# A change to a kernel

A Trainium2 kernel in Tile. Each change is traced through the code before it is run; then its result is given, and at the end why.

## The inputs

From the reference program:

~~~python
kernel_name = 'mk_cond_seq_d4_seqx_r2_1ec00c'
~~~

The reference program's inputs, by name, type and shape:

~~~text
x: float32 [8, 512, 512]
condB_dt: float32 [8]
itok_B_34_63: int32 [8]
fside_Bx16xSxS_0: float32 [8, 16, 512, 512]
itok_B_0_7: int32 [8]
condB_safetyscore: float32 [8]
mask_Bx1xSxS_bk0: bool [8, 1, 512, 512]
L0_cond_A_grid: float32 [2, 512, 512]
L0_cond_B_grid: float32 [3, 512, 512]
L1_cond_W_ada: float32 [512, 1024]
L1_cond_b_ada: float32 [1024]
L1_cond_Wq: float32 [512, 512]
L1_cond_bq: float32 [512]
L1_cond_Wk: float32 [512, 512]
L1_cond_bk: float32 [512]
L1_cond_Wv: float32 [512, 512]
L1_cond_bv: float32 [512]
L1_cond_Wo: float32 [512, 512]
L1_cond_bo: float32 [512]
L1_cond_W1: float32 [512, 2048]
L1_cond_b1: float32 [2048]
L1_cond_W2: float32 [2048, 512]
L1_cond_b2: float32 [512]
L1_cond_g2: float32 [512]
L1_cond_beta2: float32 [512]
L2_cond_Wi: float32 [8, 512, 2048]
L2_cond_bi: float32 [8, 2048]
L2_cond_Wo: float32 [8, 2048, 512]
L2_cond_bo: float32 [8, 512]
L2_cond_gamma: float32 [8, 512]
L2_cond_beta: float32 [8, 512]
L3_cond_U: float32 [512, 32]
L3_cond_V: float32 [512, 32]
L3_cond_safety_bias: float32 [512]
L3_cond_gate_w1: float32 [128, 512]
L3_cond_gate_b1: float32 [128]
L3_cond_gate_w2: float32 [1, 128]
L3_cond_gate_b2: float32 [1]
L3_cond_resp_w: float32 [512, 32]
L3_cond_resp_b: float32 [512]
~~~

## The kernel

This version passes the check below. Parts that the changes do not touch are left out, as marked.

~~~python
import math
from contextlib import ExitStack
import numpy as np
import concourse.bass as bass
import concourse.tile as tile
from concourse import mybir
from concourse.masks import make_identity
from concourse._compat import with_exitstack
F32 = mybir.dt.float32
BF16 = mybir.dt.bfloat16
I32 = mybir.dt.int32
U8 = mybir.dt.uint8
# ... lines 13 to 16 left out
NB = 8
S = 512
D = 512
P = 128
# ... lines 21 to 37 left out
    xp = ctx.enter_context(tc.tile_pool(name="xp", bufs=1))
# ... lines 39 to 49 left out
        return xp.tile([P, R, D], F32, name=f"x{b}", tag=f"x{b % 4}", bufs=1)
# ... lines 51 to 73 left out
        xp.tile([P, KC, D], F32, name=f"wada{h}", tag=f"x{2 + h}", bufs=1) for h in range(2)
# ... lines 75 to 197 left out
):
# ... lines 199 to 206 left out
    with ExitStack() as ctx:
        cp = ctx.enter_context(tc.tile_pool(name="coef", bufs=1))
        gp = ctx.enter_context(tc.tile_pool(name="edge", bufs=1))
# ... lines 210 to 222 left out
        N = n * len(blocks)
# ... lines 224 to 230 left out
        with tc.tile_pool(name="raw", bufs=1) as rp:
# ... lines 232 to 336 left out
        ):
            coefs[m] = dram.tile([S + 2 * o, D], F32, name=f"coef_{m}")
            pin(
                nc.gpsimd.dma_start(
                    coefs[m][o : o + S, :].rearrange("(p r) j -> p r j", r=R), w
# ... lines 342 to 345 left out
            if m in "qg":
                pin(nc.gpsimd.dma_start(coefs[m][S + 1 : S + 2, :], w[P - 1 : P, R - 1, :]))
# ... lines 348 to 397 left out
        pp = gp.tile([N, 3, W], F32, name="pp")
        tt(pp, ec[:, 0:3, C], fe[:, 0:3, C], ALU.mult)
        stt(pp, te, -0.5, pp, ALU.mult, ALU.add)
# ... lines 401 to 403 left out
        stt(se, pp[:, 0, :], 3.0, pp[:, 2, :], ALU.mult, ALU.add)
        stt(se, pp[:, 1, :], -4.0, se, ALU.mult, ALU.add)
# ... lines 406 to 473 left out
):
    nc = tc.nc
    with ExitStack() as ctx:
        wp = ctx.enter_context(tc.tile_pool(name="aw", bufs=1, reuse_waits="tile"))
        pp = ctx.enter_context(tc.tile_pool(name="ap", bufs=2, reuse_waits="tile"))
        ps = ctx.enter_context(tc.tile_pool(name="a_ps", bufs=1, space=PSUM, reuse_waits="tile"))
# ... lines 480 to 492 left out
        def mask_in(b, r):
            mu = pp.tile([P, S], U8, name=f"mu_{b}_{r}", tag="mu", bufs=2)
            pin(nc.sync.dma_start(mu, a["mask"][b, 0].rearrange("(p r) k -> r p k", r=R)[r]))
            mask[b, r] = mu
        def mask_out(b, r):
            m = pp.tile([P, S], BF16, name=f"mk_{b}_{r}", tag=f"mk{r}", bufs=1)
            pin(nc.scalar.activation(m, mask[b, r], AF.Copy, scale=NEG))
            mask[b, r] = m
        def x1_in(b, c):
# ... lines 502 to 505 left out
            if c % 2 == 0:
                x1t[b] = io.tile([P, 2, S], F32, name=f"x1_{b}_{c}", tag="x1", bufs=2)
# ... lines 508 to 532 left out
        def q_block(b, c, tag="m"):
            pr = ps.tile([P, S], F32, name=f"pq_{b}_{c}", tag=tag)
# ... lines 535 to 539 left out
            t = pp.tile([P, S], F32, name=f"qt_{b}_{c}", tag="qt")
# ... lines 541 to 547 left out
        def k_block(b, c, tag="m"):
            pr = ps.tile([P, S], F32, name=f"pk_{b}_{c}", tag=tag)
# ... lines 550 to 554 left out
            t = pp.tile([P, S], F32, name=f"kt_{b}_{c}", tag="kt")
# ... lines 556 to 584 left out
        def coef(n, key, p):
            if key == "e":
                t = xt[n][:, 2 * p : 2 * p + 2, :]
            else:
                tag, bufs = ("gq", 2) if key == "q" else ("gc", 3)
                t = pp.tile([P, 2, D], F32, name=f"g{key}_{n}_{p}", tag=tag, bufs=bufs)
            rows, o = grid["coefs"][key], 2 * p
            if key == "g":
                rows = rows[2 : S + 2, :]
            elif key == "q" and p == 2:
                rows, o = rows[2 : S + 2, :], 2
            else:
                rows = rows[0:S, :]
            pin(nc.sync.dma_start(t, rows.rearrange("(p r) j -> p r j", r=R)[:, o : o + 2, :]))
            gs[n, key, p] = t
        def grid_f(n):
            f = pp.tile([P, R + 2, D], F32, name=f"gf_{n}", tag="gf", bufs=1)
# ... lines 602 to 763 left out
        def head_turn(c):
            if c % 2 == 0:
                head["hT"] = io.tile([P, 2, S], F32, name=f"hT0_{c}", tag="x1", bufs=2)
# ... lines 767 to 769 left out
                tp(tr[:, r, :], h0[r][:, c * P : (c + 1) * P])
            pin(
                nc.vector.tensor_scalar(
                    hT0[c], tr.rearrange("f r p -> f (r p)"), g2[:, 0, c : c + 1],
                    g2[:, 1, c : c + 1], ALU.mult, ALU.add,
                )
            )
        def grid_early(j):
            grid_sums(1, j)
            grid_loads(1, j)
        def halves(b):
            for g in (
                q_block(b, 1), k_block(b, 1), o_block(b - 1, 0), q_block(b, 2), k_block(b, 2),
                o_block(b - 1, 1), q_block(b, 3), k_block(b, 3), o_block(b - 1, 2),
                o_block(b - 1, 3),
            ):
                next(g)
                yield
                for _ in g:
                    pass
                yield
        def fill(b, t):
            n = b + 1
            jobs = []
            if b and t == 0:
                jobs.append(v_block(b, 3))
            if b == 0:
                if t == 0:
                    homes = (("m", 1), ("tr", 2), ("tr", 2), ("ctx", 1))
                    for m in range(4):
                        jobs.append(v_block(0, m, *homes[m]))
                        if m == 0:
                            jobs.append(grid_early(2) for _ in range(1))
                        jobs.append(grid_early(j) for j in (m + 3,))
                    jobs.append(grid_early(7) for _ in range(1))
                    jobs.append(mask_out(0, r) for r in (2, 3))
                elif t == 1:
                    jobs.append(add_bv() for _ in range(1))
                elif t in (2, 3, 4, 7):
                    jobs.append(x1_back(0, (2, 3, 4, 7).index(t)) for _ in range(1))
            if n == NB:
                if t == 0:
                    head["fill"] = halves(b)
                jobs.append(
                    next(head["fill"], None)
                    for _ in range((0, 2, 2, 1, 2, 1, 2, 1, 2, 1, 2, 2, 2, 0, 0, 0)[t])
                )
            elif t in (at_q := (1 if b else 0, 5, 8)):
                jobs.append(q_block(b, at_q.index(t) + 1))
            elif t in (at_k := (2 if b else 1, 6, 9)):
                jobs.append(k_block(b, at_k.index(t) + 1))
            elif t in (3, 4, 7, 10):
                if b:
                    jobs.append(o_block(b - 1, (3, 4, 7, 10).index(t)))
            elif t == 11:
                jobs.append(q_block(n, 0))
            elif t == 13:
                jobs.append(k_block(n, 0))
            elif t >= 12:
                jobs.append(v_block(n, (12, 14, 15).index(t)))
            if n < NB:
                if t in (9, 10):
                    jobs.append(x1_in(n, c) for c in (2 * t - 18, 2 * t - 17))
                if t in (12, 13, 14, 15):
                    jobs.append(x1_back(n, t - 12) for _ in range(1))
                if t >= 12:
                    jobs.append(mask_out(n, t - 12) for _ in range(1))
                if 11 <= t < 15:
                    jobs.append(mask_in(n, t - 11) for _ in range(1))
            elif t == 8:
                jobs.append(head_stats() for _ in range(1))
            elif t in (10, 11):
                jobs.append(head_norm(r) for r in (2 * t - 20, 2 * t - 19))
            elif t in (13, 14, 15):
                jobs.append(head_turn(t - 13) for _ in range(1))
            for j in jobs:
                yield from j
        bias, ss, sums = {}, {}, {}
        pts, ctxs = {}, {}
        pin(nc.gpsimd.tensor_scalar_mul(bqk[:, 0, :], bqk[:, 0, :], QSCALE))
# ... lines 850 to 856 stand in the diff
                        a["bias"][b, 2 * hp : 2 * hp + 2].rearrange("h (p r) k -> r p h k", r=R)[r],
                    )
                )
                bias[b, c, r, u] = bt
        def add_mask(b, c, r):
            for u in range(2):
                bt = bias[b, c, r, u]
                pin(
                    nc.gpsimd.tensor_tensor(
                        bt, bt, mask[b, r][:, None, :].to_broadcast([P, 2, S]), ALU.add
                    )
                )
        def scores(b, c, r):
            for i in range(4):
                s = ps.tile([P, S], F32, name=f"s_{b}_{c}_{r}_{i}", tag=f"s{i}")
                o = i * HD
                mm(
                    s, qs[b, c][o : o + HD, r * P : (r + 1) * P], ks[b, c][o : o + HD, :],
                    True, True,
                )
                ss[i] = s
            if r == 0:
                sums[b, c] = pp.tile([P, 4, R], F32, name=f"sums_{b}_{c}", tag="sums", bufs=3)
        def softmax(b, c, r, u):
            bt = bias[b, c, r, u]
            for i in range(2):
                h = 2 * u + i
                mn = small.tile([P, 1], F32, name=f"mn_{b}_{c}_{r}_{h}", tag=f"mn{h}")
                pin(
                    nc.vector.tensor_tensor_reduce(
                        bt[:, i, :], ss[h], bt[:, i, :], -1.0, 3.0e38, ALU.add, ALU.min, mn
                    )
                )
                pin(
                    nc.scalar.activation(
                        bt[:, i, :], bt[:, i, :], AF.Exp, bias=mn, scale=-1.0,
                        accum_out=sums[b, c][:, h, r : r + 1],
                    )
                )
        def turned(b, c, r, u):
            bt = bias.pop((b, c, r, u))
            for i in range(2):
                h = 2 * u + i
                if r % 2 == 0:
                    pts[b, c, r // 2, h] = pp.tile(
                        [P, KC, 2, P], F32, name=f"pt_{b}_{c}_{r}_{h}", tag=f"pt{h}", bufs=1
                    )
                pt = pts[b, c, r // 2, h]
                tr = ps.tile([P, KC, P], F32, name=f"tr_{b}_{c}_{r}_{h}", tag="tr", bufs=2)
                for k in range(KC):
                    tp(tr[:, k, :], bt[:, i, k * P : (k + 1) * P])
                t = 4 * c + r
                if b == NB - 1:
                    early = ()
                else:
                    early = range(16)
                if i == 0 and not (u == 0 and t in early) and not (b == 0 and t in (*range(1, 8), 11)):
                    pin(nc.vector.tensor_copy(pt[:, :, r % 2, :], tr))
                else:
                    pin(nc.scalar.copy(pt[:, :, r % 2, :], tr))
        def values(b, c, g):
            if g == 0:
                ctxs[b, c] = ps.tile([P, R, P], F32, name=f"ctx_{b}_{c}", tag="ctx")
            cx = ctxs[b, c]
            p4 = [pts.pop((b, c, g, i)) for i in range(4)]
            for k in range(KC):
                for i in range(4):
                    h = 4 * c + i
                    mm(
                        cx[i * HD : (i + 1) * HD, 2 * g : 2 * g + 2, :],
                        vs[b, k][:, h * HD : (h + 1) * HD], p4[i][:, k, :, :],
                        k == 0, k == KC - 1,
                    )
        rd = [dram.tile([P, RK], F32, name=f"rd_{i}") for i in range(2)]
        def inverse(b, c):
            rs = pp.tile([P, 2, NH], F32, name=f"rs_{b}_{c}", tag="rs", bufs=2)
            sm = sums.pop((b, c)).rearrange("p h r -> p (h r)")
            pin(nc.vector.reciprocal(rs, sm[:, None, :].to_broadcast([P, 2, NH])))
            rt = pp.tile([P, 2 * NH], F32, name=f"rt_{b}_{c}", tag="rt", bufs=2)
            pin(nc.vector.transpose(rt, rs.rearrange("p u x -> p (u x)")))
            d = rd[c % 2]
            pin(nc.sync.dma_start(d, rt))
            rbs = sums["b", b, c] = pp.tile([P, S], F32, name=f"rbs_{b}_{c}", tag="rbs", bufs=1)
            rows = d.rearrange("(a u h r) j -> u h a (r j)", u=2, h=4, r=R)[0]
            for h in range(4):
                pin(
                    nc.sync.dma_start(
                        rbs[h * HD : (h + 1) * HD, :].rearrange("d (a x) -> d a x", x=P),
                        rows[h : h + 1].to_broadcast([HD, P // RK, P]),
                    )
                )
        def divide(b, c):
            rbs = sums.pop(("b", b, c))
            tag, bufs = (("gq", 2), ("gc", 3))[c // 2] if b == NB - 1 else ("ct", 6)
            ct = pp.tile([P, S], F32, name=f"ct_{b}_{c}", tag=tag, bufs=bufs)
            pin(
                nc.vector.tensor_tensor(
                    ct.rearrange("f (r a j) -> f r a j", r=R, j=RK),
                    ctxs.pop((b, c)).rearrange("f r (a j) -> f r a j", j=RK),
                    rbs.rearrange("f (a r j) -> f r a j", r=R, j=RK), ALU.mult,
                )
            )
            cts[b, c] = ct
        def drain(jobs):
            for _ in jobs:
                pass
        held = []
        units = [(b, c, r) for b in range(NB) for c in range(KC) for r in range(R)]
        n = len(units)
        mask_in(0, 0)
        grid_loads(1, -2)
        load_bias(*units[0])
        grid_loads(1, -1)
        load_w("Wv")
        mask_in(0, 1)
        load_bias(*units[1])
        load_w("Wo")
        for c in range(KC):
            x1_in(0, c)
        grid_early(0)
        mask_out(0, 0)
        pin(nc.scalar.copy(bvr, bvc[:, :, None].to_broadcast([P, KC, P])))
        add_mask(*units[0])
        drain(q_block(0, 0))
        grid_early(1)
        drain(k_block(0, 0, "ctx"))
        mask_out(0, 1)
        load_bias(*units[2])
        mask_in(0, 2)
        mask_in(0, 3)
        load_late()
        scores(*units[0])
        for i in range(n + 2):
            now = units[i] if i < n else None
            old = units[i - 1] if 1 <= i <= n else None
            two = units[i - 2] if i >= 2 else None
            if now:
                jobs = fill(now[0], 4 * now[1] + now[2])
            else:
                jobs = (head_turn(KC - 1) for _ in range(i == n))
            grid_gate(i)
            if i + 1 < n:
                add_mask(*units[i + 1])
            grid_step(i - 1, grid_pow)
            pair = two and two[2] % 2 == 1
            if pair:
                values(two[0], two[1], two[2] // 2)
            for u in range(2):
                final = i == n - 1
                ahead = now and now[0] == NB - 1 and (u or final)
                if ahead and final and u == 0:
                    softmax(*now, 0)
                    softmax(*now, 1)
                elif ahead and not final:
                    softmax(*now, u)
                    while held and now[2] == 2:
                        divide(*held.pop())
                if old:
                    turned(*old, u)
                if now and not ahead:
                    softmax(*now, u)
                while u == 0 and later:
                    later.pop(0)()
                next(jobs, None)
            if old and old[2] == R - 1:
                inverse(*old[:2])
            drain(jobs)
            split = pair and two[2] == R - 1
            if split:
                grid_step(i, lambda n, j: grid_sums(n, j, late=False))
                if now and now[0] == NB - 1 and now[1]:
# ... lines 1028 to 1035 stand in the diff
                head_load(4 * now[1] + now[2])
            grid_step(i, lambda n, j: grid_sums(n, j, early=not split))
            grid_step(i, grid_loads)
            if i + 1 < n:
                scores(*units[i + 1])
        last = [o_block(NB - 1, r, ("m", "s0", "s1", "s2")[r], KC - 1) for r in range(R)]
        for _ in range(3):
            for g in last:
                next(g, None)
        nc.sync.dma_start(x1d[NB - 1], xt[NB - 1])
        head_load(16)
        return wi0, head["x"], hT0
def mlp_stage(tc, a, small, xp, io, wo8, x1d, ident, eidx, sigs, layernorm, rstd_of, phalf, wl3, g2, b1, first):
    nc = tc.nc
    H = 256
    NG = 4
    pin = tc.keep_in_program_order
    with ExitStack() as ctx:
        wp = ctx.enter_context(tc.tile_pool(name="fw", bufs=1, reuse_waits="tile"))
        ap = ctx.enter_context(tc.tile_pool(name="fa", bufs=2, reuse_waits="tile"))
        ps = ctx.enter_context(tc.tile_pool(name="f_ps", bufs=2, space=PSUM, reuse_waits="tile"))
        dp = ctx.enter_context(tc.tile_pool(name="x2_dram", bufs=1, space=bass.MemoryType.DRAM))
        x2d = [dp.tile([P, R, D], F32, name=f"x2d_{b}") for b in range(NB)]
        def mm(out, lhsT, rhs, start, stop):
            pin(nc.tensor.matmul(out, lhsT=lhsT, rhs=rhs, start=start, stop=stop))
        def tp(out, src, idn=ident):
            pin(nc.tensor.transpose(out, src, idn))
        def add(out, x, y, op=ALU.add):
            pin(nc.vector.tensor_tensor(out, x, y, op))
        def gadd(out, x, y, op=ALU.add):
            pin(nc.gpsimd.tensor_tensor(out, x, y, op))
        def quad(t, i, j):
            return t[:, 2 * i : 2 * i + 2, H * j : H * j + H]
        n = 2 * RK
        sb = ap.tile([P, D], F32, name="sb", tag="gamma")
        qm = ap.tile([n, D], F32, name="qm", tag="gamma")
        below = wp.tile([n, RK], F32, name="below")
        qbs = {}
        def square(src, other, tag):
            junk = ap.tile([n, D], F32, name=f"junk_{tag}", tag="tmp", bufs=4)
            s = small.tile([n, 1], F32, name=f"{tag}_s", tag=f"{tag}_s")
            pin(nc.vector.tensor_tensor_reduce(junk, src, other, 1.0, 0.0, ALU.mult, ALU.add, s))
            return s
        def inverse_norm(n2):
            d = small.tile([n, 1], F32, name="gs_d", tag="gs_d")
            pin(nc.gpsimd.tensor_tensor(d, n2, phalf[:n], ALU.pow))
            pin(nc.vector.tensor_scalar(d, d, GS_EPS, None, ALU.add))
            r = small.tile([n, 1], F32, name="gs_r", tag="gs_r")
            pin(nc.vector.reciprocal(r, d))
            return r
        def gs_a(i):
            qb = ap.tile([n, D], F32, name=f"qb_{i}", tag="beta", bufs=2)
            for o in (0, RK):
                pin(
                    nc.gpsimd.dma_start(
                        qb[o : o + RK, :], qm[o + i : o + i + 1, None, :].to_broadcast([1, RK, D])
                    )
                )
            qbs[i] = qb
        def gs_b(i):
            qb = qbs.pop(i)
            n2 = square(qb, qb, "gn")
            dot = square(qm, qb, "gd")
            r = inverse_norm(n2)
            al = small.tile([n, 1], F32, name=f"al_{i}", tag="gs_al")
            pin(nc.vector.tensor_scalar(al, dot, r, r, ALU.mult, ALU.mult))
            pin(nc.vector.tensor_tensor(al, al, below[:, i : i + 1], ALU.mult))
            pin(nc.vector.scalar_tensor_tensor(qm, qb, al, qm, ALU.mult, ALU.add))
            if i + 1 < RK:
                gs_a(i + 1)
        lr = {}
        def low_rank(part):
            if part == 0:
                r = inverse_norm(square(qm, qm, "gn"))
                pin(nc.vector.tensor_scalar(qm, qm, r, None, ALU.mult))
            elif part == 1:
                tr = ps.tile([P, KC, n], F32, name="qtr", tag="tr")
                for c in range(KC):
                    tp(tr[:, c, :], qm[:, c * P : (c + 1) * P], ident[:n, :n])
                lr["qd"] = ap.tile([P, KC, n], F32, name="qd", tag="beta", bufs=2)
# ... lines 1116 to 1252 left out
        def spread(q):
# ... lines 1254 to 1257 left out
            for h in range(2):
                t.append(io.tile([P, 4, 2, R * RK], F32, name=f"bt_{q}_{h}", tag="x1", bufs=2))
# ... lines 1260 to 1271 left out
        bt = {}
        def turn(q):
            bt[q] = spread(q)
            bts[q] = {c: by_rows(bt[q], c) for c in range(KC)}
        def scale(q, c):
            v = chunk(bt[q], c)
# ... lines 1278 to 1525 left out
        def gate(q):
# ... lines 1527 to 1531 left out
            pin(nc.vector.tensor_scalar(h1, pg, 1.0 / S, gb1, ALU.mult, ALU.add))
# ... lines 1533 to 1567 left out
        def last_row(m, y):
# ... lines 1569 to 1622 left out
            pin(nc.scalar.activation(h1, pg, AF.Relu, bias=gb1, scale=1.0 / S))
# ... lines 1624 to 1735 left out
def lay_out(i):
# ... lines 1737 to 1742 left out
    arrays = {
# ... lines 1744 to 1752 left out
        "edge_f": np.concatenate([x[:, :4], x[:, : S - 5 : -1]]),
# ... lines 1754 to 1781 left out
def kernel(**inputs):
# ... lines 1783 to 1790 left out
    aps["out"] = nc.dram_tensor("out_0", (NB, S, D), F32, kind="ExternalOutput").ap()
# ... lines 1792 to 1795 left out
~~~

## The check

Each version is built for the chip and then run in the instruction-level simulator with its race detector on. The run must end, and the outputs must be finite and agree with the reference within bounds. A version can fail by a data race, a semaphore race, a deadlock, NaN or inf, wrong values, a read of memory that it has not written, or a refusal by the build. The simulator fills memory that was never written with NaN and refuses most reads of bytes that still belong to an earlier tile. Tile gives a tile its slot at its first write; tiles of one tag take their slots in the order in which the code first writes them, while other ready work may be reordered; a deadlock over slots is found when the kernel is built.

## Change 1, to the kernel above

~~~diff
--- before.py
+++ after.py
@@ -850,7 +850,8 @@
         def load_bias(b, c, r):
             for u in range(2):
                 hp = 2 * c + u
-                bt = pp.tile([P, 2, S], F32, name=f"bt_{b}_{r}_{hp}", tag="bt", bufs=8)
+                tag, bufs = ("gq", 2) if (b, c, r) == units[-1] else ("bt", 8)
+                bt = pp.tile([P, 2, S], F32, name=f"bt_{b}_{r}_{hp}", tag=tag, bufs=bufs)
                 pin(
                     nc.sync.dma_start(
                         bt,
@@ -1028,8 +1029,10 @@
                     held.append(two[:2])
                 else:
                     divide(two[0], two[1])
-            if i + 3 < n:
+            if i + 3 < n - 1:
                 load_bias(*units[i + 3])
+            if i + 3 == n - 2:
+                load_bias(*units[-1])
             if now and now[0] and now[1:] == ((2, 3) if now[0] < NB - 1 else (3, 3)):
                 nc.sync.dma_start(x1d[now[0] - 1], xt[now[0] - 1])
             if now and now[0] == NB - 1:
~~~

### Trace

1. The diff, hunk by hunk.
   - Hunk 1: in `load_bias` the two tiles of `units[-1]` move from tag `bt` (8 slots) to tag `gq` (2 slots). Shape `[P, 2, S]` F32, the DMA and the key `bias[b, c, r, u]` stay.
   - Hunk 2: the loop's loads now cover `i + 3 < n - 1`, and at `i + 3 == n - 2` `load_bias(*units[-1])` is issued as well.

2. Load counts. `units` has 8 x 4 x 4 = 128 entries, so n = 128 and `units[-1]` is (7, 3, 3), index 127. Units 0, 1 and 2 load before the loop. Trip i = 0 loads unit 3, and trip i = 60 loads unit 63. At i = 123, 126 < 127 loads unit 126, and then 126 == 126 loads unit 127. At i = 124, 127 < 127 is false, and neither branch fires again. Every unit is loaded exactly once, and unit 127 one trip earlier than before. `add_mask(*units[127])` runs at i = 126, so the dictionary key exists by then.

3. Is the new tile too big for `gq`? `coef` makes `[P, 2, D]` F32 there, 2 x 512 x 4 = 4096 bytes per partition. `[P, 2, S]` is also 4096. The slot size and the pool total do not grow. The `bt` tag loses its last two tiles, which only relieves it.

4. Who else holds `gq`? There are two other users. `coef` uses it with `key == "q"` for the grid of a later block. `divide` uses it through `(("gq", 2), ("gc", 3))[c // 2] if b == NB - 1`, so ct(7,0) and ct(7,1) each take one `gq` slot, while ct(7,2) and ct(7,3) go to `gc`.

5. When are ct(7,0) and ct(7,1) first written? `split` needs `two[2] == 3`. For (7,0,3), index 115, that is i = 117, where now = (7,1,1). `now[1]` is nonzero, so the pair goes to `held`. At i = 118, now = (7,1,2), and at u = 1 `ahead` is true and `final` false, so `while held and now[2] == 2: divide(*held.pop())` writes ct(7,0). For (7,1,3), index 119, `held` gets it at i = 121, and at i = 122, now = (7,2,2), ct(7,1) is written. Both stand in the code before i = 123, so in tag order they precede the two new bias tiles. They fill both `gq` slots.

6. When do those slots come free? A slot passes on once every accessor of its tile is done. The tiles are stored as `cts[b, c] = ct` for the output projection. The body of `o_block` is left out, but its call sites are printed: `fill` and `halves` call it only for `b - 1`, at most block 6. Block 7 appears only in `last = [o_block(NB - 1, r, ...) for r in range(R)]`, after the loop over `range(n + 2)`. So the printed call sites place the reads of ct(7,0) and ct(7,1) after i = 129.

7. What does unit 127 need before that? The bias DMA at i = 123 writes `bt` in `gq`. `add_mask` reads it at i = 126, `softmax(7,3,3,u)` at i = 127, and `turned` at i = 128 through `tp(tr[:, k, :], bt[:, i, ...])` on TensorE. `values(7,3,1)` follows at i = 129, and then `divide(7,3)`.

8. Could the `o_block` matmuls run ahead of those transposes and free the slots? The MLP stage's `mm` and `tp` are printed with `pin`. The attention stage's own `mm` and `tp` are left out. The Trainium skill (TensorE page) says matmuls start and complete in program order, but that speaks of issued order and not of the scheduler's choice. A second path does not rest on it. The DMA of unit 127 is pinned on the sync queue at i = 123, ahead of the pinned DMAs of `inverse(7,2)` at i = 124 and `inverse(7,3)` at i = 128, which write `rbs`. ct(7,2) and ct(7,3) need those `rbs` tiles. In addition, a projection accumulates over all four c, and ct(7,3) needs P of unit 127 itself.

9. Closing the cycle: bias tile 127 waits for ct(7,0)'s slot. That slot waits for the last of four block 7 projections reading it, each held behind `turned(7,3,3)` in TensorE's order. `turned` waits for softmax 127, which waits for the bias tile. The tags `s0`, `s1` and `s2` given to `last` add to this, since three of the four projections write PSUM tags that softmax 127 must first release after reading `ss[h]`. Those projections cannot start before softmax 127, so ct(7,0) cannot be freed early even if TensorE order were loose.

10. Other hazards. The early load at i = 123 would not race, because slot release orders it. Nothing is read unwritten. The DMA target and source shapes are unchanged.

11. Forecast: the cycle is present on every schedule. Both `gq` slots are held from i = 118 and i = 122 until after the loop, while unit 127 wants them at i = 123. Tile finds slot cycles at build, so the first failure should be a deadlock there.

Verdict before the run: it deadlocks (chance of passing: 3 in 100).

### Result

The version deadlocked.

~~~text
DeadlockException: Deadlock detected!
Tile w1_3_10992 (needed by I-10993, InstDMACopy from kernel.py::192) is waiting for a slot of tag 'x3' of pool 'xp' (bufs=1); all of that tag's slots are held by x7_7726.
Tile wi_1_0_11123 (needed by I-11124, InstDMACopy from kernel.py::192) is waiting for a slot of tag 'x0' of pool 'xp' (bufs=1); all of that tag's slots are held by w1_0_10061.
Tile wi_1_1_11199 (needed by I-11200, InstDMACopy from kernel.py::192) is waiting for a slot of tag 'x1' of pool 'xp' (bufs=1); all of that tag's slots are held by w1_1_10204.
Tile bt_7_3_6_10640 (needed by I-10641, InstDMACopy from kernel.py::856) is waiting for a slot of tag 'gq' of pool 'ap' (bufs=2); all of that tag's slots are held by ct_7_0_10243, ct_7_1_10533.
Tile wi_1_2_11286 (needed by I-11287, InstDMACopy from kernel.py::192) is waiting for a slot of tag 'x2' of pool 'xp' (bufs=1); all of that tag's slots are held by w1_2_10907.
Tile ctx_7_3_10842 (needed by I-10843, InstMatmult from kernel.py::482) is waiting for a slot of tag 'ctx' of pool 'a_ps' (bufs=1); all of that tag's slots are held by ctx_7_2_10569.
If the tiles on a line above must be live at the same time, raise bufs= for their tag or give some of them another tag.
  line 1795, in kernel: with tile.TileContext(nc) as tc:
~~~

## Trying a fix

Step 9, resting on steps 5 and 6, found the `gq` cycle: `bt_7_3_6_10640` waits at `bufs=2` for `ct_7_0_10243` and `ct_7_1_10533`. The repair needs slots outside that cycle; `gc` has three, and `divide(7, 3)` follows `turned(7, 3, 3, u)`.

~~~diff
--- before.py
+++ after.py
@@ -851,5 +851,5 @@
             for u in range(2):
                 hp = 2 * c + u
-                tag, bufs = ("gq", 2) if (b, c, r) == units[-1] else ("bt", 8)
+                tag, bufs = ("gc", 3) if (b, c, r) == units[-1] else ("bt", 8)
                 bt = pp.tile([P, 2, S], F32, name=f"bt_{b}_{r}_{hp}", tag=tag, bufs=bufs)
                 pin(
~~~

The two bias tiles take `gc` slots at i = 123, and `ct_7_2` takes the third at i = 126. `ct_7_3` at i = 129 reuses a bias slot whose last reads are the transposes at i = 128, so no wait points forward. Both shapes fill 4096 bytes, so no space is added. The remaining risk is a left-out tile holding `gc` in block 7; printed coefficient loads likely end earlier. Chance of passing: 86 in 100.

The patched version passed the check.

The run, not on a chip, confirms that the patch cures the fault and keeps the early load. The two bias tiles hold two of the three `gc` slots until the transposes at i = 128; `ct_7_3` adds no wait on the transposes, which `values` already needs. "Both shapes fill 4096 bytes" holds for bias and coefficient tiles; a ct tile, `[P, S]`, fills 2048. That the coefficients end earlier was a guess at left-out lines, and the pass shows only that no slot cycle remained.

## Why change 1 failed

Rule, from the check's account of slots and the message: a slot passes on only when every reader of its tile is done, and tiles of a tag are served in code order. A tile therefore must not be left with only slots whose tiles have a last reader that waits on it. Before the change, the bias of unit 127 used `bt` with 8 slots, so `divide` could leave its ct tiles in `gq` until `last`.

On a chip. The build stops while the instructions are being ordered, so no program exists and nothing reaches a chip.

The trace in hindsight. The trace's forecast was right, and by the reported cause. Steps 4 to 6 decided it, and their recounts hold.

Steps 6 and 8 rested partly on the left-out body of `o_block`: that it reads `cts`, and that it "accumulates over all four c". Step 9's "TensorE's order" rested on the left-out attention `mm` and `tp`; its argument from `s0` to `s2` needs neither of them, but takes from the left-out `o_block` that its third argument is the PSUM tag. Step 8 was wrong that its second path does not rest on an order of the matmuls. A slot passes on when the readers of its own tile are done, and a matmul that reads ct(7,0) needs neither ct(7,2) nor ct(7,3), even if its accumulation group does later. On step 8's second path, late `rbs` tiles therefore hold ct(7,0) back only where TensorE's order puts a reader of ct(7,0) behind a matmul that needs them. The message settles that both ct tiles were still held, and its `ctx` line fits the sync-queue order of step 8, by which `rbs` for `divide(7, 2)` comes after the bias DMA. The patched version moves only the bias tiles and passes, which bears out that their place in `gq` was the fault.

To carry over. When a tile is moved to another pool tag, list every tile first written before it under that tag, including tags picked by an expression as in `divide`, and count the slots: the moved tile needs one that is free, or comes free without a reader that itself waits on the moved tile. Check the same for the tiles written after it under that tag, which may now wait for its slot.
